# A change to a kernel

A Trainium2 kernel in Tile for eight cores. Each change is traced through the code before it is run; then its result is given, and at the end why.

## The inputs

From the reference program:

~~~python
kernel_name = 'mk_adaln_d1_jaxref_r4_916952'
~~~

The reference program's inputs, by name, type and shape, before any split over the cores:

~~~text
L0_attn_x: bfloat16 [2, 2048, 256]
L0_attn_ln1_w: bfloat16 [256]
L0_attn_ln1_b: bfloat16 [256]
L0_attn_q_w: bfloat16 [64, 256]
L0_attn_q_b: bfloat16 [64]
L0_attn_k_w: bfloat16 [64, 256]
L0_attn_k_b: bfloat16 [64]
L0_attn_v_w: bfloat16 [256, 256]
L0_attn_v_b: bfloat16 [256]
L0_attn_o_w: bfloat16 [256, 256]
L0_attn_o_b: bfloat16 [256]
L0_attn_ln2_w: bfloat16 [256]
L0_attn_ln2_b: bfloat16 [256]
L0_attn_f1_w: bfloat16 [1024, 256]
L0_attn_f1_b: bfloat16 [1024]
L0_attn_f2_w: bfloat16 [256, 1024]
L0_attn_f2_b: bfloat16 [256]
L0_ffn_gate_w: bfloat16 [8, 256]
L0_ffn_w1: bfloat16 [8, 1024, 256]
L0_ffn_b1: bfloat16 [8, 1024]
L0_ffn_w2: bfloat16 [8, 256, 1024]
L0_ffn_b2: bfloat16 [8, 256]
L0_c: bfloat16 [2, 256]
L0_wmod: bfloat16 [256, 1536]
~~~

## The kernel

This version passes the check below.

~~~python
from contextlib import ExitStack
from concourse import bass, mybir
BF = mybir.dt.bfloat16
F16 = mybir.dt.float16
F32 = mybir.dt.float32
I32 = mybir.dt.int32
U32 = mybir.dt.uint32
ALU = mybir.AluOpType
ACT = mybir.ActivationFunctionType
ENG = mybir.EngineType
ALL = ("core_a", "core_b", "hbm")
SHARE = {
    "w1n": ("raw", 4), "f1n": ("raw", 4), "ys": ("raw", 4), "f2n": ("raw", 4), "w2n": ("raw", 4),
    "cT0": ("raw", 4), "cT1": ("raw", 4),
    "ho": ("ho", 1), "pre": ("ho", 1), "h": ("xe", 2), "x": ("xe", 2), "xe": ("xe", 2), "x1": ("x1", 1), "xf": ("x1", 1),
    "fw": ("hs", 2), "hs": ("hs", 2), "w1T": ("pe", 2), "w2T": ("pe", 2), "pe": ("pe", 2),
    "wmod": ("wy", 1), "cmp0": ("wy", 1), "cmp1": ("xb", 1),
    "n0": ("n", 2), "hn": ("n", 2), "hn2": ("n", 2), "n3": ("n", 2),
    "xnT": ("xnT", 1), "x2T": ("xnT", 1), "eqk": ("eqk", 1), "posr": ("eqk", 1),
}
def input_shard_spec():
    return {
        "L0_attn_x": ("core_a", ("core_b", "hbm"), None),
        "L0_c": ("core_a", None),
        "L0_ffn_w1": (ALL, None, None),
        "L0_ffn_w2": (ALL, None, None),
    }
def kernel(tc, ins, outs):
    nc = tc.nc
    V, S, G, T = nc.vector, nc.scalar, nc.gpsimd, nc.tensor
    out = outs[0]
    def a(n):
        return ins["L0_attn_" + n]
    def f(n):
        return ins["L0_ffn_" + n]
    with tc.sbuf_pool(name="sb", bufs=1) as sb, tc.psum_pool(name="ps", bufs=1) as pp, ExitStack() as es:
        def tl(shape, dt, name, bufs=1):
            tag, bufs = SHARE.get(name, (name, bufs))
            return sb.tile(shape, dt, name=name, tag=tag, bufs=bufs)
        def pt(shape, dt, name, tag="ps", bufs=5):
            return pp.tile(shape, dt, name=name, tag=tag, bufs=bufs)
        kvall = tl([64, 8, 260], BF, "kvall")
        w1all = [tl([128, 8, 1024], BF, f"w1all{k}") for k in range(2)]
        w2all = tl([128, 8, 2048], BF, "w2all")
        oall = [tl([128, 8, 256], BF, f"oall{i}") for i in range(4)]
        cc = es.enter_context(
            tc.collective(
                replica_groups=[list(range(8))],
                shared_outs=[t[:] for t in [kvall, *w1all, w2all, *oall]],
                sems=7,
            )
        )
        es.enter_context(tc.manual_schedule(engines={ENG.PE, ENG.DVE, ENG.Activation, ENG.Pool}))
        ones = tl([128, 256], BF, "ones")
        V.memset(ones[:], 1.0)
        idb = tl([128, 128], BF, "idb")
        G.affine_select(out=idb[:], in_=ones[:, 0:128], pattern=[[-1, 128]], compare_op=ALU.is_equal, fill=0.0, base=0, channel_multiplier=1)
        eps = tl([128, 1], F32, "eps")
        V.memset(eps[:], 1e-5)
        one = tl([128, 1], F32, "one")
        V.memset(one[:], 1.0)
        warm = tl([128, 1], F32, "warm")
        S.activation(warm[:], eps[:], ACT.Tanh)
        neg1 = tl([128, 1], F32, "neg1")
        V.memset(neg1[:], -1.0)
        va6 = tl([6, 128], BF, "va6")
        qkb = tl([128, 128], BF, "qkb")
        V.memset(qkb[:], 0.0)
        V.memset(qkb[32:33, :], 1.0)
        vbo = tl([128, 256], BF, "vbo")
        V.memset(vbo[:], 0.0)
        vr = tl([128, 128], BF, "vr")
        V.memset(vr[:], 0.0)
        yls = [tl([128, 2, 1024], BF, f"yl{j}") for j in range(2)]
        V.memset(yls[0][:], 0.0)
        crow = tl([2, 128], BF, "crow")
        x = tl([128, 4, 256], BF, "x")
        xv = a("x")[0].rearrange("(i p) d -> p i d", p=128)
        wmod = tl([128, 2, 1536], BF, "wmod")
        wm = ins["L0_wmod"].rearrange("(k p) f -> p k f", p=128)
        qkn = tl([128, 256], BF, "qkn")
        wvn = tl([128, 2, 256], BF, "wvn")
        won = tl([128, 2, 256], BF, "won")
        w1n = tl([128, 8, 256], BF, "w1n")
        f1n = tl([128, 8, 256], BF, "f1n")
        f2n = tl([128, 2, 1024], BF, "f2n")
        w2n = tl([128, 2, 1024], BF, "w2n")
        rows = tl([1, 2, 256], BF, "rows")
        gwn = tl([8, 256], BF, "gwn")
        L = nc.sync.dma_start
        L(out=x[:, 0:2, :], in_=xv[:, 0:2, :])
        L(out=crow[:], in_=ins["L0_c"][:, :].rearrange("o (k p) -> (o k) p", p=128))
        L(out=x[:, 2:4, :], in_=xv[:, 2:4, :])
        L(out=wmod[:, :, 0:512], in_=wm[:, :, 0:512])
        L(out=w1n[:], in_=f("w1")[0].rearrange("(h p) d -> p h d", p=128))
        L(out=qkn[0:64, :], in_=a("q_w")[:, :])
        L(out=qkn[64:128, :], in_=a("k_w")[:, :])
        L(out=won[:], in_=a("o_w").rearrange("(k p) d -> p k d", p=128))
        L(out=wvn[:], in_=a("v_w").rearrange("(k p) d -> p k d", p=128))
        L(out=wmod[:, :, 512:1536], in_=wm[:, :, 512:1536])
        L(out=f1n[:], in_=a("f1_w").rearrange("(h p) d -> p h d", p=128))
        L(out=w2n[:], in_=f("w2")[0].rearrange("(k p) h -> p k h", p=128))
        L(out=f2n[:], in_=a("f2_w").rearrange("(k p) h -> p k h", p=128))
        def vec(dst, lo, n, src):
            G.dma_start(out=dst[lo : lo + n, :], in_=src.rearrange("(k p) -> k p", p=128))
        vec(va6, 0, 2, a("ln1_w"))
        vec(va6, 2, 2, a("ln1_b"))
        vec(va6, 4, 2, a("v_b"))
        G.dma_start(out=qkb[0:1, 0:64], in_=a("q_b").rearrange("(o p) -> o p", o=1))
        G.dma_start(out=qkb[0:1, 64:128], in_=a("k_b").rearrange("(o p) -> o p", o=1))
        G.dma_start(out=rows[:, 0, :], in_=a("o_b").rearrange("(o p) -> o p", o=1))
        G.dma_start(out=rows[:, 1, :], in_=a("f2_b").rearrange("(o p) -> o p", o=1))
        G.dma_start(out=gwn[:], in_=f("gate_w")[:, :])
        vec(vr, 88, 2, a("ln2_w"))
        vec(vr, 90, 2, a("ln2_b"))
        vec(vr, 92, 8, a("f1_b"))
        G.dma_start(out=vr[0:64, :], in_=f("b1").rearrange("e (h p) -> (e h) p", p=128))
        G.dma_start(out=vr[64:80, :], in_=f("b2").rearrange("e (h p) -> (e h) p", p=128))
        va = tl([128, 4, 260], BF, "va")
        G.memset(va[:, :, 256:260], 1.0)
        onesf = tl([128, 128], F32, "onesf")
        G.memset(onesf[:], 1.0)
        negm = tl([128, 128], F32, "negm")
        G.memset(negm[:], -1.0 / 256)
        idf = tl([128, 128], F32, "idf")
        G.affine_select(out=idf[:], in_=onesf[:], pattern=[[-1, 128]], compare_op=ALU.is_equal, fill=0.0, base=0, channel_multiplier=1)
        mask = tl([128, 3, 128], BF, "mask")
        G.memset(mask[:, 1, :], 1.0)
        for j in (0, 2):
            G.affine_select(out=mask[:, j, :], in_=ones[:, 0:128], pattern=[[1, 128]], compare_op=ALU.is_ge, fill=0.0, base=0, channel_multiplier=-1)
        pid = G.partition_id()
        wtab = tl([128, 8, 4], F32, "wtab")
        G.memset(wtab[:], 0.0)
        for p in (1, 2, 3, 5, 6, 7):
            G.memset(wtab[:, p, 0 : p % 4], 1.0)
        wsel = tl([128, 4], F32, "wsel")
        G.tensor_copy(wsel[:], wtab[:, bass.ds(pid, 1), :].rearrange("p o r -> p (o r)"))
        id2 = tl([64, 2, 64], BF, "id2")
        for j in range(2):
            G.tensor_copy(id2[:, j, :], idb[0:64, 0:64])
        wid = tl([64, 3, 128], BF, "wid")
        for r in range(3):
            G.tensor_scalar(out=wid[:, r, :], in0=id2[:].rearrange("p a b -> p (a b)"), scalar1=wsel[0:64, r : r + 1], scalar2=None, op0=ALU.mult)
        ust = tl([128, 128], BF, "ust")
        def stats(src, tiles, name):
            n = len(tiles)
            st = tl([128, n, 6], F32, name + "st")
            mv = tl([128, n, 2], F32, name + "mv")
            for j, i in enumerate(tiles):
                V.bn_stats(st[:, j, :], src[:, i, :])
            for j in range(n):
                V.bn_aggr(mv[:, j, :], st[:, j, :])
            return mv
        def rstd_sqrt(mv, name):
            n = mv.shape[1]
            sd = tl([128, n], F32, name + "sd")
            S.activation(sd[:], mv[:, :, 1], ACT.Sqrt, bias=eps[:])
            r = tl([128, n], F32, name + "r")
            V.reciprocal(out=r[:], in_=sd[:])
            return r, sd
        def rstd_newton(E, mv, name):
            n = mv.shape[1]
            v = tl([128, n], F32, name + "v")
            E.tensor_scalar(out=v[:], in0=mv[:, :, 1], scalar1=1e-5, scalar2=None, op0=ALU.add)
            y = tl([128, n], F32, name + "y0")
            E.tensor_scalar(out=y[:].bitcast(I32), in0=v[:].bitcast(I32), scalar1=-0.5, scalar2=float(0x5F3759DF), op0=ALU.mult, op1=ALU.add)
            for it in range(2):
                s = tl([128, n], F32, f"{name}s{it}")
                E.tensor_tensor(out=s[:], in0=y[:], in1=y[:], op=ALU.mult)
                c = tl([128, n], F32, f"{name}c{it}")
                y2 = tl([128, n], F32, f"{name}y{it + 1}")
                if E is V:
                    E.scalar_tensor_tensor(out=c[:], in0=s[:], scalar=-0.5, in1=v[:], op0=ALU.mult, op1=ALU.mult)
                    E.scalar_tensor_tensor(out=y2[:], in0=c[:], scalar=1.5, in1=y[:], op0=ALU.add, op1=ALU.mult)
                else:
                    E.tensor_tensor(out=c[:], in0=s[:], in1=v[:], op=ALU.mult)
                    E.tensor_scalar(out=c[:], in0=c[:], scalar1=-0.5, scalar2=1.5, op0=ALU.mult, op1=ALU.add)
                    E.tensor_tensor(out=y2[:], in0=c[:], in1=y[:], op=ALU.mult)
                y = y2
            return y
        def send(dst, src, s):
            cc.remote_dma_broadcast_einops(dst, src, remote_sem=cc.sems[s], repeat="R p f -> S p R f")
        def gt(shape, dt, name):
            return pt(shape, dt, name, tag="gp", bufs=3)
        def warm_pe(n, dep=None, tag="gp"):
            p = pt([128, 256], F32, "wp", tag=tag, bufs={"gp": 3, "ps": 5}[tag])
            d = ones[:, 0:128] if dep is None else dep
            for _ in range(n):
                T.matmul(p[0 : d.shape[1], :], d, ones[:], start=True, stop=True)
        def evac(E, dst, src):
            (E.copy if E is S else E.tensor_copy)(dst, src)
        def trans1q(E, src, dst, k, q):
            p = gt([128, 512], BF, "tp")
            for t in range(4):
                T.transpose(p[:, t * 128 : t * 128 + 128], src[:, q * 4 + t, k * 128 : k * 128 + 128], idb[:])
            evac(E, dst[:, q * 512 : q * 512 + 512], p[:])
        def trans2q(E, src, dst, q):
            p = gt([128, 2, 256], BF, "tp")
            for t in range(2):
                for k in range(2):
                    c = (q * 2 + t) * 128
                    T.transpose(p[:, t, k * 128 : k * 128 + 128], src[:, k, c : c + 128], idb[:])
            evac(E, dst[:, q * 512 : q * 512 + 512], p[:].rearrange("p t d -> p (t d)"))
        def norm1(E, src, dst, i, mv, j, r, nm=None):
            if E is S:
                S.activation(dst[:, i, :], src[:, i, :], ACT.Identity, bias=nm[:], scale=r[:, j : j + 1])
            else:
                V.tensor_scalar(out=dst[:, i, :], in0=src[:, i, :], scalar1=mv[:, j, 0:1], scalar2=r[:, j : j + 1], op0=ALU.subtract, op1=ALU.mult)
        def negmean(mv, j, r, name):
            nm = tl([128, 1], F32, name)
            V.scalar_tensor_tensor(out=nm[:], in0=mv[:, j, 0:1], scalar=-1.0, in1=r[:, j : j + 1], op0=ALU.mult, op1=ALU.mult)
            return nm
        def bc(t, n=2):
            return t.unsqueeze(1).to_broadcast([128, n, 256])
        A, B = (0, 1), (2, 3)
        hA, hB = slice(0, 2), slice(2, 4)
        cp = pt([128, 2], BF, "cp")
        T.transpose(cp[:], crow[:], idb[0:2, 0:2])
        kv0 = T.partition_id() // 4 * 4
        th = tl([128, 2], F32, "th")
        S.activation(th[:], cp[:], ACT.Tanh, scale=0.5)
        S.activation(warm[:], th[:, 0:1], ACT.Sqrt, scale=0.0)
        mv0A = stats(x, A, "l0A")
        ch = tl([128, 2], F32, "ch")
        V.tensor_scalar(out=ch[:], in0=cp[:], scalar1=0.5, scalar2=None, op0=ALU.mult)
        scc = tl([128, 2], BF, "scc")
        V.scalar_tensor_tensor(out=scc[:], in0=th[:], scalar=1.0, in1=ch[:], op0=ALU.add, op1=ALU.mult)
        warm_pe(3)
        mp = pt([128, 512], F32, "mp")
        for k in range(2):
            T.matmul(mp[:], scc[:, k : k + 1].to_broadcast([128, 128]), wmod[:, k, 0:512], start=(k == 0), stop=(k == 1))
        warm_pe(3)
        mv0B = stats(x, B, "l0B")
        r0A, _ = rstd_sqrt(mv0A, "l0A")
        n0 = tl([128, 4, 256], BF, "n0")
        norm1(V, x, n0, 0, mv0A, 0, r0A)
        norm1(V, x, n0, 1, mv0A, 1, r0A)
        r0B, _ = rstd_sqrt(mv0B, "l0B")
        norm1(V, x, n0, 2, mv0B, 0, r0B)
        sa = tl([128, 256], BF, "sa")
        ca1 = tl([128, 256], BF, "ca1")
        S.activation(ca1[:], mp[:, 256:512], ACT.Identity, bias=one[:])
        S.copy(sa[:], mp[:, 0:256])
        norm1(V, x, n0, 3, mv0B, 1, r0B)
        h = tl([128, 4, 256], BF, "h")
        V.tensor_tensor(out=n0[:, hA, :], in0=n0[:, hA, :], in1=bc(ca1[:]), op=ALU.mult)
        V.tensor_tensor(out=n0[:, hB, :], in0=n0[:, hB, :], in1=bc(ca1[:]), op=ALU.mult)
        V.tensor_tensor(out=h[:, hA, :], in0=n0[:, hA, :], in1=bc(sa[:]), op=ALU.add)
        V.tensor_tensor(out=h[:, hB, :], in0=n0[:, hB, :], in1=bc(sa[:]), op=ALU.add)
        w1T = tl([128, 2, 1024], BF, "w1T")
        for q in range(2):
            trans1q(S, w1n, w1T[:, 0, :], 0, q)
        send(w1all[0][:, :, 0:512], w1T[:, 0, 0:512], 1)
        wqp = pt([128, 2, 128], BF, "wqp")
        for k in range(2):
            T.transpose(wqp[:, k, :], qkn[:, k * 128 : k * 128 + 128], idb[:])
        wqk = tl([128, 2, 128], BF, "wqk")
        S.copy(wqk[:], wqp[:])
        wop = pt([128, 2, 256], BF, "wop")
        for k in range(2):
            for o in range(2):
                T.transpose(wop[:, k, o * 128 : o * 128 + 128], won[:, o, k * 128 : k * 128 + 128], idb[:])
        woT = tl([128, 2, 256], BF, "woT")
        S.copy(woT[:], wop[:])
        mv1A = stats(h, A, "l1A")
        warm_pe(4)
        wvp = pt([128, 2, 256], F32, "wvp")
        for k in range(2):
            for m in range(2):
                T.matmul(wvp[:, k, :], wvn[:, m, k * 128 : k * 128 + 128], woT[:, m, :], start=(m == 0), stop=(m == 1))
        vcp = pt([128, 6], BF, "vcp")
        T.transpose(vcp[:], va6[:], idb[0:6, 0:6])
        r1A, _ = rstd_sqrt(mv1A, "l1A")
        wov = tl([128, 2, 256], BF, "wov")
        S.copy(wov[:], wvp[:])
        hn = tl([128, 4, 256], BF, "hn")
        norm1(V, h, hn, 0, mv1A, 0, r1A)
        norm1(V, h, hn, 1, mv1A, 1, r1A)
        for q in range(2):
            trans1q(S, w1n, w1T[:, 1, :], 1, q)
        mv1B = stats(h, B, "l1B")
        v6 = tl([128, 6], F32, "v6")
        V.tensor_copy(v6[:], vcp[:])
        vcb = tl([128, 2], BF, "vcb")
        V.tensor_copy(vcb[:], vcp[:, 4:6])
        mcp = pt([128, 8], F32, "mcp")
        for j, c0 in enumerate((512, 640, 1280, 1408, 768, 896, 1024, 1152)):
            for k in range(2):
                T.matmul(mcp[:, j : j + 1], wmod[:, k, c0 : c0 + 128], scc[:, k : k + 1], start=(k == 0), stop=(k == 1))
        mcs = tl([128, 8], F32, "mcs")
        S.copy(mcs[:], mcp[:])
        r1B, sd1B = rstd_sqrt(mv1B, "l1B")
        nm1B = negmean(mv1B, 1, r1B, "l1Bnm")
        norm1(V, h, hn, 2, mv1B, 0, r1B)
        norm1(S, h, hn, 3, mv1B, 1, r1B, nm1B)
        S.activation(warm[:], hn[:, 3, 0:1], ACT.Exp, scale=0.0)
        warm_pe(3)
        vbp = pt([1, 256], F32, "vbp")
        for m in range(2):
            T.matmul(vbp[:], vcb[:, m : m + 1], woT[:, m, :], start=(m == 0), stop=(m == 1))
        V.tensor_copy(vbo[0:1, :], vbp[:])
        mc = tl([128, 8], F32, "mc")
        lo = tl([128, 4], F32, "lo")
        hi = tl([128, 4], F32, "hi")
        sg = tl([128, 4], F32, "sg")
        G.tensor_scalar(out=lo[:], in0=mcs[:, 0:4], scalar1=-0.25, scalar2=None, op0=ALU.min)
        G.tensor_scalar(out=hi[:], in0=mcs[:, 0:4], scalar1=0.25, scalar2=None, op0=ALU.max)
        G.tensor_scalar(out=sg[:], in0=mcs[:, 0:4], scalar1=0.0, scalar2=None, op0=ALU.is_ge)
        G.tensor_tensor(out=hi[:], in0=hi[:], in1=lo[:], op=ALU.subtract)
        G.tensor_tensor(out=hi[:], in0=hi[:], in1=sg[:], op=ALU.mult)
        G.tensor_tensor(out=mc[:, 0:4], in0=hi[:], in1=lo[:], op=ALU.add)
        G.tensor_copy(mc[:, 4:6], mcs[:, 4:6])
        G.tensor_scalar(out=mc[:, 6:8], in0=mcs[:, 6:8], scalar1=1.0, scalar2=None, op0=ALU.add)
        ga, gb, sb_, cb1 = mc[:, 0:2], mc[:, 2:4], mc[:, 4:6], mc[:, 6:8]
        def transposed(src, dst, tiles, w, b, E1):
            n = len(tiles) * 128
            c0 = tiles[0] * 128
            p = pt([128, 2, n], BF, "xtp")
            for k in range(2):
                for j, i in enumerate(tiles):
                    T.transpose(p[:, k, j * 128 : j * 128 + 128], src[:, i, k * 128 : k * 128 + 128], idb[:])
            for k in range(2):
                if k and E1 is S:
                    S.activation(dst[:, k, c0 : c0 + n], p[:, k, :], ACT.Identity, bias=b[:, k : k + 1], scale=w[:, k : k + 1])
                else:
                    V.tensor_scalar(out=dst[:, k, c0 : c0 + n], in0=p[:, k, :], scalar1=w[:, k : k + 1], scalar2=b[:, k : k + 1], op0=ALU.mult, op1=ALU.add)
        xnT = tl([128, 2, 512], BF, "xnT")
        transposed(hn, xnT, A, v6[:, 0:2], v6[:, 2:4], V)
        kp = gt([128, 4, 64], F32, "kp")
        T.matmul(kp[:], ones[:, 0:128], qkb[:, 64:128].unsqueeze(1).to_broadcast([128, 4, 64]), start=True, stop=False, skip_group_check=True)
        vps = [gt([128, 2, 256], F32, "vp") for _ in range(2)]
        def vbias(vp):
            T.matmul(vp[:], ones[:, 0:128], vbo[:].unsqueeze(1).to_broadcast([128, 2, 256]), start=True, stop=False, skip_group_check=True)
        transposed(hn, xnT, B, v6[:, 0:2], v6[:, 2:4], S)
        vbias(vps[0])
        def kmm(i):
            for k in range(2):
                T.matmul(kp[:, i, :], xnT[:, k, i * 128 : i * 128 + 128], wqk[:, k, 64:128], start=False, stop=(k == 1), skip_group_check=True)
        def vmm(i):
            for k in range(2):
                T.matmul(vps[i // 2][:, i % 2, :], xnT[:, k, i * 128 : i * 128 + 128], wov[:, k, :], start=False, stop=(k == 1), skip_group_check=True)
        for i in (0, 1):
            kmm(i)
        for i in (0, 1):
            vmm(i)
        for i in (2, 3):
            kmm(i)
        vbias(vps[1])
        for i in (2, 3):
            vmm(i)
        ek = tl([128, 4, 64], F32, "ek")
        k2 = tl([128, 4, 2, 64], BF, "k2")
        S.copy(va[:, 0, 0:256], vps[0][:, 0, :])
        V.tensor_copy(va[:, 1, 0:256], vps[0][:, 1, :])
        S.activation(ek[:], kp[:], ACT.Exp, bias=neg1[:])
        V.scalar_tensor_tensor(out=k2[:, :, 0, :], in0=ek[:], scalar=1.0, in1=kp[:], op0=ALU.min, op1=ALU.max)
        S.copy(va[:, 2, 0:256], vps[1][:, 0, :])
        V.tensor_copy(va[:, 3, 0:256], vps[1][:, 1, :])
        qp = pt([128, 256], F32, "qp")
        for hf in range(2):
            R = slice(hf * 64, hf * 64 + 64)
            T.matmul(qp[R, :], qkb[:, 0:64], ones[:], start=True, stop=False)
            for k in range(2):
                T.matmul(qp[R, :], wqk[:, k, 0:64], xnT[:, k, hf * 256 : hf * 256 + 256], start=False, stop=(k == 1))
        S.copy(k2[:, :, 1, :], k2[:, :, 0, :])
        kTp = pt([128, 4, 128], BF, "kTp")
        for i in range(4):
            T.transpose(kTp[:, i, :], k2[:, i, :, :].rearrange("p a b -> p (a b)"), idb[:])
        kvp = pt([64, 257], F32, "kvp")
        for i in range(4):
            T.matmul(kvp[:], k2[:, i, 0, :], va[:, i, 0:257], start=(i == 0), stop=(i == 3))
        kv = tl([64, 260], BF, "kv")
        V.memset(kv[:, 256:260], 0.0)
        V.tensor_copy(kv[:, 0:257], kvp[:])
        send(kvall[:], kv[:], 0)
        send(w1all[0][:, :, 512:1024], w1T[:, 0, 512:1024], 1)
        send(w1all[1][:], w1T[:, 1, :], 1)
        kT = tl([128, 256], BF, "kT")
        for hf in range(2):
            R = slice(hf * 64, hf * 64 + 64)
            V.tensor_copy(kT[R, :].rearrange("p (j t) -> p j t", j=2), kTp[R, hf * 2 : hf * 2 + 2, :])
        eq = tl([128, 256], F32, "eqk")
        S.activation(eq[:], qp[:], ACT.Exp, bias=neg1[:])
        qT = tl([128, 256], BF, "qT")
        V.scalar_tensor_tensor(out=qT[:], in0=eq[:], scalar=1.0, in1=qp[:], op0=ALU.min, op1=ALU.max)
        obp = gt([128, 2, 256], F32, "obp")
        T.matmul(obp[:], ones[0:1, 0:128], rows[:], start=True, stop=True)
        ob = tl([128, 2, 256], F32, "ob")
        S.copy(ob[:], obp[:])
        h0p = pt([128, 257], F32, "h0p")
        for i in range(2):
            T.matmul(h0p[:], k2[:, i, :, :].rearrange("p a b -> p (a b)"), va[:, i, 0:257], start=(i == 0), stop=(i == 1))
        h0 = tl([128, 257], BF, "h0")
        S.copy(h0[:], h0p[:])
        ho = tl([128, 4, 256], F32, "ho")
        for i in range(4):
            G.tensor_tensor(out=ho[:, i, :], in0=h[:, i, :], in1=ob[:, 0, :], op=ALU.add)
        sT = []
        for hf in range(2):
            R = slice(hf * 64, hf * 64 + 64)
            sp = gt([128, 384], F32, "sp")
            T.matmul(sp[:, 0:256], kT[R, 0:128], qT[R, 0:256], start=True, stop=True)
            T.matmul(sp[:, 256:384], kT[R, 128:256], qT[R, 128:256], start=True, stop=True)
            s_ = tl([128, 384], BF, f"sT{hf}")
            V.tensor_tensor(out=s_[:], in0=sp[:], in1=mask[:].rearrange("p a b -> p (a b)"), op=ALU.mult)
            sT.append(s_)
        gtp = pt([128, 2, 8], BF, "gtp")
        for k in range(2):
            T.transpose(gtp[:, k, :], gwn[:, k * 128 : k * 128 + 128], idb[0:8, 0:8])
        gT = tl([128, 2, 8], F32, "gT")
        S.copy(gT[:], gtp[:])
        gap = gt([128, 256], F32, "gap")
        for k in range(2):
            T.matmul(gap[:, k * 128 : k * 128 + 128], mc[:, k : k + 1].to_broadcast([128, 128]), idf[:], start=True, stop=True)
        gar = tl([128, 256], F32, "gar")
        S.copy(gar[:], gap[:])
        w2T = tl([128, 2048], BF, "w2T")
        trans2q(S, w2n, w2T, 0)
        trans2q(V, w2n, w2T, 1)
        nps = []
        for i in range(4):
            hf, j = i // 2, i % 2
            R = slice(hf * 64, hf * 64 + 64)
            np_ = pt([128, 257], F32, "nump")
            T.matmul(np_[:], sT[hf][:, j * 128 : j * 128 + 128], va[:, hf * 2, 0:257], start=True, stop=False)
            if j:
                T.matmul(np_[:], sT[hf][:, 256:384], va[:, i, 0:257], start=False, stop=False)
            if hf:
                T.matmul(np_[:], qT[R, j * 128 : j * 128 + 128], h0[R, :], start=False, stop=False)
            nps.append(np_)
        gS = tl([128, 2, 8], F32, "gS")
        for k in range(2):
            G.tensor_scalar(out=gS[:, k, :], in0=gT[:, k, :], scalar1=cb1[:, k : k + 1], scalar2=None, op0=ALU.mult)
        xb = tl([128, 4, 256], F32, "xb")
        xbr = tl([128, 256], F32, "xbr")
        G.tensor_tensor(out=xbr[:], in0=gar[:], in1=ob[:, 1, :], op=ALU.mult)
        fw = tl([128, 4160], BF, "fw")
        f1T = fw[:, 0:2048].rearrange("p (k h) -> p k h", k=2)
        f2T = fw[:, 2048:4160].rearrange("p (t d) -> p t d", t=8)
        vrp = gt([128, 128], BF, "vrp")
        T.transpose(vrp[:], vr[:], idb[:])
        vc = tl([128, 128], F32, "vc")
        S.copy(vc[:], vrp[:])
        trans2q(S, w2n, w2T, 2)
        trans2q(V, w2n, w2T, 3)
        send(w2all[:], w2T[:], 2)
        gad = tl([128, 2, 128], BF, "gad")
        for k in range(2):
            S.activation(gad[:, k, :], idb[:], ACT.Identity, scale=mc[:, k : k + 1])
        S.activation(warm[:], vc[:, 0:1], ACT.Sqrt, scale=0.0)
        for i in range(4):
            G.tensor_tensor(out=xb[:, i, :], in0=x[:, i, :], in1=xbr[:], op=ALU.add)
        cc.wait_inc(cc.sems[0], 16, acquire=[kvall[:]])
        cc.wait_inc(cc.sems[1], 48, acquire=[w1all[0][:], w1all[1][:]])
        pfp = pt([128, 257], F32, "pfp")
        for r in range(3):
            T.matmul(pfp[:], wid[:, r, :], kvall[:, bass.ds(kv0 + r, 1), 0:257].rearrange("p o f -> p (o f)"), start=(r == 0), stop=(r == 2))
        pf = tl([128, 257], BF, "pf")
        V.tensor_copy(pf[:], pfp[:])
        for i in range(4):
            hf, j = i // 2, i % 2
            R = slice(hf * 64, hf * 64 + 64)
            T.matmul(nps[i][:], qT[R, j * 128 : j * 128 + 128], pf[R, :], start=False, stop=True)
        x1 = tl([128, 4, 256], F32, "x1")
        den = tl([128, 4], F32, "den")
        def den1(i):
            V.tensor_scalar(out=den[:, i : i + 1], in0=nps[i][:, 256:257], scalar1=1e-6, scalar2=None, op0=ALU.add)
        def rec1(i):
            V.reciprocal(out=den[:, i : i + 1], in_=den[:, i : i + 1])
        def x11(i):
            V.scalar_tensor_tensor(out=x1[:, i, :], in0=nps[i][:, 0:256], scalar=den[:, i : i + 1], in1=ho[:, i, :], op0=ALU.mult, op1=ALU.add)
        hn2 = tl([128, 4, 256], BF, "hn2")
        x2T = tl([128, 2, 512], BF, "x2T")
        den1(0), den1(1), rec1(0), rec1(1), x11(0), x11(1)
        for q in range(2):
            for k in range(2):
                trans1q(S, f1n, f1T[:, k, :], k, q)
        cc.wait_inc(cc.sems[2], 16, acquire=[w2all[:]])
        def gate2(E, q):
            p = gt([128, 2, 256], F32, "tp")
            for t in range(2):
                for k in range(2):
                    c = (q * 2 + t) * 128
                    T.matmul(p[:, t, k * 128 : k * 128 + 128], f2n[:, k, c : c + 128], gad[:, k, :], start=True, stop=True)
            evac(E, f2T[:, q * 2 : q * 2 + 2, 0:256], p[:])
        mv2A = stats(x1, A, "l2A")
        den1(2), den1(3), rec1(2), rec1(3)
        gsp = gt([128, 2, 8], F32, "gsp")
        for k in range(2):
            T.matmul(gsp[:, 0, :], negm[:], gS[:, k, :], start=(k == 0), stop=(k == 1))
        for k in range(2):
            T.matmul(gsp[:, 1, :], sb_[:, k : k + 1].to_broadcast([128, 128]), gT[:, k, :], start=(k == 0), stop=(k == 1))
        gsc = tl([128, 2, 8], F32, "gsc")
        V.tensor_copy(gsc[:], gsp[:])
        gC = tl([128, 2, 8], F32, "gC")
        gaC = tl([128, 2, 8], BF, "gaC")
        for k in range(2):
            G.tensor_tensor(out=gC[:, k, :], in0=gsc[:, 0, :], in1=gS[:, k, :], op=ALU.add)
        for k in range(2):
            G.tensor_scalar(out=gaC[:, k, :], in0=gC[:, k, :], scalar1=mc[:, k : k + 1], scalar2=None, op0=ALU.mult)
        r2A, sd2A = rstd_sqrt(mv2A, "l2A")
        S.activation(warm[:], sd2A[:, 0:1], ACT.Gelu, scale=0.0)
        norm1(V, x1, hn2, 0, mv2A, 0, r2A)
        norm1(V, x1, hn2, 1, mv2A, 1, r2A)
        gate2(V, 0)
        warm_pe(8)
        transposed(hn2, x2T, A, vc[:, 88:90], vc[:, 90:92], V)
        x11(2), x11(3)
        mv2B = stats(x1, B, "l2B")
        r2B = rstd_newton(V, mv2B, "l2B")
        norm1(V, x1, hn2, 2, mv2B, 0, r2B)
        norm1(V, x1, hn2, 3, mv2B, 1, r2B)
        pre = tl([128, 4, 256], F32, "pre")
        for i in range(4):
            G.tensor_tensor(out=pre[:, i, :], in0=x1[:, i, :], in1=gar[:], op=ALU.mult)
            G.tensor_tensor(out=pre[:, i, :], in0=pre[:, i, :], in1=xb[:, i, :], op=ALU.add)
        G.affine_select(out=ust[:], in_=ones[:, 0:128], pattern=[[1, 128]], compare_op=ALU.is_gt, fill=0.0, base=0, channel_multiplier=-1)
        iota8 = tl([128, 8], F32, "iota8")
        G.iota(iota8[:], pattern=[[1, 8]], base=0, channel_multiplier=0, allow_small_or_imprecise_dtypes=True)
        slotid = tl([128, 4], F32, "slotid")
        G.iota(slotid[:], pattern=[[128, 4]], base=0, channel_multiplier=1, allow_small_or_imprecise_dtypes=True)
        iota1 = tl([128, 512], F16, "iota1")
        G.iota(iota1[:], pattern=[[1, 512]], base=1, channel_multiplier=0, allow_small_or_imprecise_dtypes=True)
        x2 = tl([128, 4, 256], F32, "x2")
        n3 = tl([128, 4, 256], BF, "n3")
        xf = tl([128, 2, 2, 2, 128], F32, "xf")
        lg = tl([128, 4, 8], F32, "lg")
        mx = tl([128, 4, 8], F32, "mx")
        mi = tl([128, 4, 8], U32, "mi")
        mif = tl([128, 4, 2], F32, "mif")
        m12 = tl([128, 4, 2, 8], BF, "m12")
        yp, gls = {}, {}
        def f1mm(hf, t):
            gp = gt([128, 256], F32, "gp")
            for k in range(2):
                T.matmul(gp[:], f1T[:, k, t * 128 : t * 128 + 128], x2T[:, k, hf * 256 : hf * 256 + 256], start=(k == 0), stop=(k == 1))
            gls[t] = gl = tl([128, 256], BF, "gl", bufs=4)
            S.activation(gl[:], gp[:], ACT.Gelu, bias=vc[:, 92 + t : 93 + t])
        def f2mm(hf, t):
            for j in range(2):
                if t == 0:
                    yp[hf, j] = pt([128, 264], F32, "yp")
                T.matmul(yp[hf, j][:], gls[t][:, j * 128 : j * 128 + 128], f2T[:, t, :], start=(t == 0), stop=(t == 7), skip_group_check=True)
        def addx2(hf):
            for j in range(2):
                V.tensor_tensor(out=x2[:, hf * 2 + j, :], in0=yp[hf, j][:, 0:256], in1=pre[:, hf * 2 + j, :], op=ALU.add)
        def xftrans(hf, E):
            p = pt([128, 2, 2, 128], F32, "xfp")
            for j in range(2):
                for k in range(2):
                    T.transpose(p[:, j, k, :], pre[:, hf * 2 + j, k * 128 : k * 128 + 128], idf[:])
            for j in range(2):
                evac(E, xf[:, hf, j, :, :], p[:, j, :, :])
        def logits(hf):
            for j in range(2):
                for k in range(2):
                    T.matmul(yp[hf, j][:, 256:264], xf[:, hf, j, k, :], gC[:, k, :], start=False, stop=False, skip_group_check=True)
        def top2(hf, r3):
            tiles = (A, B)[hf]
            for j, i in enumerate(tiles):
                V.scalar_tensor_tensor(out=lg[:, i, :], in0=yp[hf, j][:, 256:264], scalar=r3[:, j : j + 1], in1=gsc[:, 1, :], op0=ALU.mult, op1=ALU.add)
            for i in tiles:
                V.max(mx[:, i, :], lg[:, i, :])
            for i in tiles:
                V.max_index(mi[:, i, :], mx[:, i, :], lg[:, i, :])
            R = (hA, hB)[hf]
            V.tensor_copy(mif[:, R, :], mi[:, R, 0:2])
            V.tensor_tensor(
                out=m12[:, R, :, :],
                in0=iota8[:].unsqueeze(1).unsqueeze(1).to_broadcast([128, 2, 2, 8]),
                in1=mif[:, R, :].unsqueeze(3).to_broadcast([128, 2, 2, 8]),
                op=ALU.is_equal,
            )
        f1mm(0, 0)
        fgp = pt([128, 8, 8], F32, "fgp")
        for t in range(8):
            for k in range(2):
                T.matmul(fgp[:, t, :], f2n[:, k, t * 128 : t * 128 + 128], gaC[:, k, :], start=(k == 0), stop=(k == 1))
        f1mm(0, 1)
        S.copy(f2T[:, :, 256:264], fgp[:])
        V.memset(yls[1][:], 0.0)
        gb2 = tl([128, 8, 2], F32, "gb2")
        G.tensor_tensor(out=gb2[:], in0=vc[:, 64:80].rearrange("p (e k) -> p e k", k=2), in1=gb.unsqueeze(1).to_broadcast([128, 8, 2]), op=ALU.mult)
        for t in range(2, 10):
            if t < 8:
                f1mm(0, t)
            if t in (2, 3, 5):
                gate2(S, {2: 1, 3: 2, 5: 3}[t])
            f2mm(0, t - 2)
            if t == 8:
                xftrans(0, V)
        transposed(hn2, x2T, B, vc[:, 88:90], vc[:, 90:92], V)
        logits(0)
        addx2(0)
        mv3A = stats(x2, A, "l3A")
        r3A = rstd_newton(V, mv3A, "l3A")
        for t in range(10):
            if t < 8:
                f1mm(1, t)
            if t >= 2:
                f2mm(1, t - 2)
            if t == 3:
                xftrans(1, V)
            if t == 6:
                logits(1)
        top2(0, r3A)
        norm1(V, x2, n3, 0, mv3A, 0, r3A)
        norm1(V, x2, n3, 1, mv3A, 1, r3A)
        S.activation(warm[:], gls[7][:, 0:1], ACT.Sqrt, scale=0.0)
        warm_pe(8)
        addx2(1)
        mv3B = stats(x2, B, "l3B")
        r3B, _ = rstd_sqrt(mv3B, "l3B")
        warm_pe(8, n3[:, 0, 0:128])
        top2(1, r3B)
        for j in range(2):
            norm1(S, x2, n3, 2 + j, mv3B, j, r3B, negmean(mv3B, j, r3B, f"l3Bnm{j}"))
        dl = tl([128, 4], F32, "dl")
        g12 = tl([128, 2, 4], F32, "g12")
        warm_pe(8)
        zero8 = tl([128, 8], F32, "zero8")
        V.memset(zero8[:], 0.0)
        bs = tl([128, 2, 9], F32, "bs")
        V.memset(bs[:], 0.0)
        rkp = pt([128, 5, 2, 8], F32, "rkp")
        mflat = m12[:].rearrange("p i c e -> p i (c e)")
        rflat = rkp[:].rearrange("p i c e -> p i (c e)")
        T.matmul(rflat[:, 0:4, :], ust[:], mflat, start=True, stop=False, skip_group_check=True)
        for i in range(4):
            T.matmul(rflat[:, i + 1 : 5, :], ones[:, 0:128], mflat[:, i : i + 1, :].to_broadcast([128, 4 - i, 16]), start=False, stop=False, skip_group_check=True)
            T.matmul(rkp[:, :, 1, :], ones[:, 0:128], m12[:, i, 0:1, :].to_broadcast([128, 5, 8]), start=False, stop=(i == 3), skip_group_check=True)
        slots = tl([128, 8], I32, "slots")
        V.tensor_scalar(out=slots[:], in0=rkp[:, 4, 1, :], scalar1=1.0, scalar2=None, op0=ALU.max)
        rk2 = tl([128, 4, 2, 8], F32, "rk2")
        V.scalar_tensor_tensor(out=rk2[:], in0=rkp[:, 0:4, :, :], scalar=1.0, in1=m12[:], op0=ALU.add, op1=ALU.mult)
        G.tensor_tensor(out=dl[:], in0=mx[:, :, 1], in1=mx[:, :, 0], op=ALU.subtract)
        S.activation(dl[:], dl[:], ACT.Tanh, scale=0.5)
        G.tensor_scalar(out=g12[:, 0, :], in0=dl[:], scalar1=-0.5, scalar2=0.5, op0=ALU.mult, op1=ALU.add)
        G.tensor_scalar(out=g12[:, 1, :], in0=dl[:], scalar1=0.5, scalar2=0.5, op0=ALU.mult, op1=ALU.add)
        rk = tl([128, 4, 8], F32, "rk")
        V.tensor_tensor(out=rk[:], in0=rk2[:, :, 0, :], in1=rk2[:, :, 1, :], op=ALU.add)
        warm_pe(12)
        WHY = "sums of 0/1 masks over this core's 512 tokens, each token choosing two different experts"
        shp = {}
        regv = {}
        for eng, nm, et in ((T, "t", ENG.PE), (V, "v", ENG.DVE), (S, "s", ENG.Activation)):
            _, cv = nc.values_load_multi_w_load_instructions(slots[0:1, :], engines=[et], min_val=1, max_val=512, skip_runtime_bounds_check_because=WHY)
            regs = [eng.shape_register(e) for e in range(8)]
            for q in range(2):
                eng.move_shape(regs[q * 4 : q * 4 + 4], [[(1, cv[q * 4 + j])] for j in range(4)])
            shp[nm] = regs
        cmp_ = [tl([128, 2, 1024], BF, f"cmp{c}") for c in range(2)]
        cT = [tl([128, 4, 512], BF, f"cT{c}") for c in range(2)]
        posr = tl([128, 2, 512], F16, "posr")
        pos = tl([128, 4, 2], F16, "pos")
        pes, xes, hss, pys = {}, {}, {}, {}
        def sr(ap, nm, e):
            return ap.shape_from_register(shp[nm][e])
        def onehot(e):
            pes[e] = pe = tl([128, 4, 512], BF, "pe")
            for i in range(4):
                V.tensor_scalar(out=sr(pe[:, i, :], "v", e), in0=sr(iota1[:], "v", e), scalar1=rk[:, i, e : e + 1], scalar2=None, op0=ALU.is_equal)
        def gather(e):
            xes[e] = xe = tl([128, 2, 512], BF, "xe", bufs=2)
            for d in range(2):
                px = pt([128, 512], F32, "px")
                for i in range(4):
                    T.matmul(sr(px[:], "t", e), n3[:, i, d * 128 : d * 128 + 128], sr(pes[e][:, i, :], "t", e), start=(i == 0), stop=(i == 3))
                if d == 0:
                    V.tensor_scalar(out=sr(xe[:, d, :], "v", e), in0=sr(px[:], "v", e), scalar1=cb1[:, d : d + 1], scalar2=sb_[:, d : d + 1], op0=ALU.mult, op1=ALU.add)
                else:
                    S.activation(sr(xe[:, d, :], "s", e), sr(px[:], "s", e), ACT.Identity, bias=sb_[:, d : d + 1], scale=cb1[:, d : d + 1])
        def hidden(e, t):
            if t == 0:
                hss[e] = tl([128, 8, 512], BF, "hs")
            hs = hss[e]
            ph = pt([128, 512], F32, "ph")
            for k in range(2):
                T.matmul(sr(ph[:], "t", e), w1all[k][:, e, t * 128 : t * 128 + 128], sr(xes[e][:, k, :], "t", e), start=(k == 0), stop=(k == 1))
            b = vc[:, e * 8 + t : e * 8 + t + 1]
            if t % 2 == 0:
                V.tensor_scalar(out=sr(hs[:, t, :], "v", e), in0=sr(ph[:], "v", e), scalar1=b, scalar2=0.0, op0=ALU.add, op1=ALU.max)
            else:
                S.activation(sr(hs[:, t, :], "s", e), sr(ph[:], "s", e), ACT.Relu, bias=b)
        def output(e, j):
            d = j // 4
            if j % 4 == 0:
                pys[e, d] = pt([128, 512], F32, "py", tag="gp", bufs=3)
            py = pys[e, d]
            for t in (j % 4 * 2, j % 4 * 2 + 1):
                T.matmul(sr(py[:], "t", e), w2all[:, e, t * 256 + d * 128 : t * 256 + d * 128 + 128], sr(hss[e][:, t, :], "t", e), start=(t == 0), stop=(t == 7))
            if j % 4 == 3:
                S.activation(sr(yls[e % 2][:, d, 0:512], "s", e), sr(py[:], "s", e), ACT.Identity, bias=gb2[:, e, d : d + 1], scale=gb[:, d : d + 1])
        def compact(e, E1):
            yl = yls[e % 2]
            V.tensor_copy(cmp_[0][:, :, bass.ds(base[V][8 + e], 512)], yl[:, :, 0:512])
            E1.tensor_copy(cmp_[1][:, :, bass.ds(base[E1][16 + e], 512)], yl[:, :, bass.ds(base[E1][e], 512)])
        def combiner(j):
            G.tensor_scalar(out=cT[j % 2][:, j // 2, :], in0=posr[:, j % 2, :], scalar1=slotid[:, j // 2 : j // 2 + 1], scalar2=None, op0=ALU.is_equal)
        onehot(0)
        onehot(1)
        gather(0)
        rks = tl([128, 5, 2, 8], F32, "rks")
        V.tensor_copy(rks[:], rkp[:])
        for c in range(2):
            V.tensor_tensor_scan(out=bs[:, c, 1:9], data0=rks[:, 4, c, :], data1=zero8[:], initial=0.0, op0=ALU.add, op1=ALU.add)
        vals = tl([128, 3, 8], I32, "vals")
        off = tl([128, 2, 8], F32, "off")
        pm = tl([128, 4, 2, 8], F32, "pm")
        vf = tl([128, 3, 8], F32, "vf")
        G.tensor_copy(vf[:, 0, :], rks[:, 4, 0, :])
        G.tensor_copy(vf[:, 1, :], bs[:, 0, 0:8])
        G.tensor_tensor(out=vf[:, 2, :], in0=bs[:, 1, 0:8], in1=bs[:, 0, 0:8], op=ALU.subtract)
        G.tensor_copy(vals[:], vf[:])
        G.tensor_copy(off[:, 0, :], bs[:, 0, 0:8])
        G.tensor_tensor(out=off[:, 1, :], in0=bs[:, 1, 0:8], in1=bs[:, 0, 1:9], op=ALU.subtract)
        G.tensor_tensor(out=pm[:], in0=rks[:, 0:4, :, :], in1=off[:].unsqueeze(1).to_broadcast([128, 4, 2, 8]), op=ALU.add)
        G.tensor_tensor(out=pm[:], in0=pm[:], in1=m12[:], op=ALU.mult)
        base = {}
        def bases(E, eng):
            _, base[E] = nc.values_load_multi_w_load_instructions(vals[0:1, :, :].rearrange("p a e -> p (a e)"), engines=[eng], min_val=0, max_val=512, skip_runtime_bounds_check_because=WHY)
        bases(G, ENG.Pool)
        for e in range(-1, 8):
            for t in range(8):
                if e + 1 < 8:
                    hidden(e + 1, t)
                if e >= 0:
                    output(e, t)
                if t == 3:
                    if e + 2 < 8:
                        gather(e + 2)
                    if e >= 1:
                        compact(e - 1, G if e < 7 else V)
            if e + 3 < 8:
                onehot(e + 3)
            if e == -1:
                pos32 = tl([128, 4, 2], F32, "pos32")
                V.tensor_reduce(out=pos32[:], in_=pm[:], axis=mybir.AxisListType.X, op=ALU.add)
                V.tensor_copy(pos[:], pos32[:])
                bases(V, ENG.DVE)
                for c in range(2):
                    pp_ = pt([128, 512], F32, "posp")
                    for i in range(4):
                        T.matmul(pp_[:, i * 128 : i * 128 + 128], pos[:, i, c : c + 1].to_broadcast([128, 128]), idb[:], start=True, stop=True)
                    S.copy(posr[:, c, :], pp_[:])
            if e < 7:
                combiner(e + 1)
        warm_pe(8, tag="ps")
        compact(7, V)
        ys = tl([128, 2, 4, 256], BF, "ys")
        for c in range(2):
            for s in range(4):
                tp = pt([128, 256], BF, "tp")
                for d in range(2):
                    T.transpose(tp[:, d * 128 : d * 128 + 128], cmp_[c][:, d, s * 128 : s * 128 + 128], idb[:])
                (S.copy if s % 2 else V.tensor_copy)(ys[:, c, s, :], tp[:])
        for i in range(4):
            ab = [pt([128, 256], F32, "ab") for c in range(2)]
            for c in range(2):
                for s in range(4):
                    T.matmul(ab[c][:], cT[c][:, s, i * 128 : i * 128 + 128], ys[:, c, s, :], start=(s == 0), stop=(s == 3))
            o1 = tl([128, 256], F32, "o1", bufs=2)
            V.scalar_tensor_tensor(out=o1[:], in0=ab[0][:], scalar=g12[:, 0, i : i + 1], in1=x2[:, i, :], op0=ALU.mult, op1=ALU.add)
            o2 = tl([128, 256], BF, f"o2{i}")
            V.scalar_tensor_tensor(out=o2[:], in0=ab[1][:], scalar=g12[:, 1, i : i + 1], in1=o1[:], op0=ALU.mult, op1=ALU.add)
            send(oall[i][:], o2[:], 3 + i)
        ov = out.rearrange("b n d -> (b n) d").rearrange("(r i p) d -> p i r d", r=8, p=128)
        for i in range(4):
            cc.wait_inc(cc.sems[3 + i], 16, acquire=[oall[i][:]])
            (nc.sync if i % 2 == 0 else nc.scalar).dma_start(out=ov[:, i, :, :], in_=oall[i][:])
~~~

## The check

Each version is built for the chip and then run in the instruction-level simulator with its race detector on. The run must end, and the outputs must be finite and agree with the reference within bounds. A version can fail by a data race, a semaphore race, a deadlock, NaN or inf, wrong values, a read of memory that it has not written, or a refusal by the build. The simulator fills memory that was never written with NaN and refuses most reads of bytes that still belong to an earlier tile. Tile gives a tile its slot at its first write; tiles of one tag take their slots in the order in which the code first writes them, while other ready work may be reordered; a deadlock over slots is found when the kernel is built.

## Change 1, to the kernel above

~~~diff
--- before.py
+++ after.py
@@ -1,5 +1,6 @@
 from contextlib import ExitStack
 from concourse import bass, mybir
+from concourse.libnrt import PhysicalAddress, get_dma_mask_from_physical, logical_to_physical_core_id
 BF = mybir.dt.bfloat16
 F16 = mybir.dt.float16
 F32 = mybir.dt.float32
@@ -754,6 +755,7 @@
                 for d in range(2):
                     T.transpose(tp[:, d * 128 : d * 128 + 128], cmp_[c][:, d, s * 128 : s * 128 + 128], idb[:])
                 (S.copy if s % 2 else V.tensor_copy)(ys[:, c, s, :], tp[:])
+        o2s = {}
         for i in range(4):
             ab = [pt([128, 256], F32, "ab") for c in range(2)]
             for c in range(2):
@@ -761,10 +763,22 @@
                     T.matmul(ab[c][:], cT[c][:, s, i * 128 : i * 128 + 128], ys[:, c, s, :], start=(s == 0), stop=(s == 3))
             o1 = tl([128, 256], F32, "o1", bufs=2)
             V.scalar_tensor_tensor(out=o1[:], in0=ab[0][:], scalar=g12[:, 0, i : i + 1], in1=x2[:, i, :], op0=ALU.mult, op1=ALU.add)
-            o2 = tl([128, 256], BF, f"o2{i}")
+            o2s[i] = o2 = tl([128, 256], BF, f"o2{i}")
             V.scalar_tensor_tensor(out=o2[:], in0=ab[1][:], scalar=g12[:, 1, i : i + 1], in1=o1[:], op0=ALU.mult, op1=ALU.add)
-            send(oall[i][:], o2[:], 3 + i)
+        for arm in tc.SwitchCoreId([ENG.Pool]):
+            rank = arm.logical % 8
+            phys = logical_to_physical_core_id(arm.logical - rank, arm.node_id_4, trn_type="TRN2")
+            pa = PhysicalAddress.from_phys(phys)
+            for i in range(4):
+                cc.remote_dma(
+                    oall[i][:, rank, :],
+                    o2s[i][:],
+                    remote_sem=cc.sems[3 + i],
+                    pid=pa.pnc,
+                    routing_id=pa.rid,
+                    dma_engine_mask=get_dma_mask_from_physical(arm.pa.phys, phys),
+                )
         ov = out.rearrange("b n d -> (b n) d").rearrange("(r i p) d -> p i r d", r=8, p=128)
         for i in range(4):
-            cc.wait_inc(cc.sems[3 + i], 16, acquire=[oall[i][:]])
+            cc.wait_inc(cc.sems[3 + i], 96, acquire=[oall[i][:]])
             (nc.sync if i % 2 == 0 else nc.scalar).dma_start(out=ov[:, i, :, :], in_=oall[i][:])
~~~

### Trace

1. Hunks, in order.
   - Import: three names from `concourse.libnrt` (`PhysicalAddress`, `get_dma_mask_from_physical`, `logical_to_physical_core_id`).
   - `o2s = {}`: a Python dict, no memory.
   - `o2s[i] = o2 = tl([128, 256], BF, f"o2{i}")`: same tile, same tags `o20`..`o23`, one buffer each. `send(oall[i][:], o2[:], 3 + i)` is removed; it touched `oall[0..3]` on all cores and semaphores 3..6.
   - `for arm in tc.SwitchCoreId([ENG.Pool])`: one arm per core on the Pool queue. Each arm issues four `cc.remote_dma` calls from `o2s[i][:]` to `oall[i][:, rank, :]`, semaphores 3..6.
   - `cc.wait_inc(cc.sems[3 + i], 16, ...)` becomes 96, for i = 0..3. The store of `oall[i]` to `ov` is unchanged.

2. Sources. Can a remote DMA read `o2s[i]` before it is written, or after its slot is reused? The writer is `V.scalar_tensor_tensor(out=o2[:], in0=ab[1][:], ...)` for the same i, traced before the switch. The dict maps 0..3 to four tiles with four different tags, none of them in `SHARE`, so no later tile takes their slots. The read is a Pool-side instruction on a tracked tile, so Tile gives it a dependency on the Vector write. `o1` alternates between two buffers, as before. The sources hold the right data.

3. Shapes. `oall[i]` is `[128, 8, 256]` BF, so `oall[i][:, rank, :]` is `[128, 256]`, matching `o2s[i]`, `[128, 256]` BF. Rank runs 0..7: rank 0 gives columns 0..255 of the flattened 2048, rank 3 gives 768..1023, rank 7 gives 1792..2047. In bounds, and disjoint between senders. The final view `(r i p) d -> p i r d` puts r where rank indexes, so the slot order is right for a receiver that gets all eight writes. SBUF use does not grow.

4. Destination core, by hand, from `rank = arm.logical % 8` and `logical_to_physical_core_id(arm.logical - rank, ...)`.
   - Arm 0: rank 0, target 0 - 0 = 0.
   - Arm 1: rank 1, target 1 - 1 = 0.
   - Arm 4: rank 4, target 4 - 4 = 0.
   - Arm 7: rank 7, target 7 - 7 = 0.

   `replica_groups=[list(range(8))]` has a single group of logical cores 0..7, so every arm names logical core 0. `pid=pa.pnc` and `routing_id=pa.rid` both come from that `phys`. The loop inside an arm runs over i, not over destinations. So the all-to-all exchange has become a gather onto core 0.

5. Count on core 0. Is 96 reachable there? In the passing code each send on eight cores is waited for as 16, and the three sends on semaphore 1 as 48, so one broadcast gives 2 per sender at a receiver. The new call carries `dma_engine_mask=get_dma_mask_from_physical(arm.pa.phys, phys)`, and its increment plausibly follows the number of engines in the mask. A total of 96 over eight senders averages 12, which would fit four senders at 16 and four at 8. The body of that function is not printed, so the sum cannot be confirmed. It is taken here as the intended total. The Trainium skill's DMA page says a completion semaphore is raised by engines that finish independently, so only the full total proves that all data has landed. If 96 is that full total, core 0's acquire is sound.

6. Count on cores 1..7. Who raises semaphores 3..6 there? The removed `send` used `repeat="R p f -> S p R f"` and reached every core. After the change, the remaining users of `cc.sems` are `send(kvall[:], ..., 0)`, three sends on 1, `send(w2all[:], ..., 2)`, and the new `remote_dma` calls on 3..6. By step 4 those all signal at core 0. On core 5, say, semaphore 3 receives nothing from core 0, from core 7, or from its own arm, since arm 5 targets 0 as well. It stays at 0.

7. Is the wait restricted to core 0? The closing loop is
   `cc.wait_inc(cc.sems[3 + i], 96, acquire=[oall[i][:]])`
   followed by the `dma_start`. It is indented outside the `for arm in tc.SwitchCoreId` body, and no condition on the core surrounds it. Every core runs it.
   - i = 0: core 0 waits for 96 and goes on. Core 1 waits for 96 with the value at 0, and the `nc.sync` store of `oall[0]` waits behind the acquire.
   - i = 1: core 1 is in the same state on semaphore 4, with the store on the `nc.scalar` queue.
   - i = 3: the same on semaphore 6.

   No later instruction raises these semaphores, because the loop is the end of the kernel. Could a remote signal be addressed by the local core's view, so that each sender also counts locally? The only semaphore named is `remote_sem`, paired with `pid` and `routing_id` of core 0; no printed line gives a local increment. Cores 1..7 never end, whatever the schedule.

8. Would the build refuse first? The Pool queue issues the DMAs from SBUF to SBUF with no cast and no PSUM operand, and `o2` and `oall` are both BF. `oall` is among `shared_outs`, so it is a permitted remote target. `cc.remote_dma` and `tc.SwitchCoreId` are builder calls not printed in full; nothing visible breaks their arguments. Whether the builder compares a semaphore's sends with its waits per core is not visible either. A refusal remains a smaller possibility.

9. Races at core 0. Could a fast core's write into `oall[i]` meet an earlier use of it? Nothing before the final loop reads or writes `oall`; the tiles have their own tags. The eight writes go to eight separate rank slices, and the store reads only after the acquire. No conflict, provided that 96 is the full total. If the true total exceeded 96, the wait could be met early, but cores 1..7 would still stop.

10. Pool ordering. The four remote DMAs now sit inside an arm, after all four `o2` tiles; Tile schedules such a block as a unit. Does anything before them on Pool depend on their completion? The earlier Pool work (`combiner`, `compact`) feeds the final matmuls and reads nothing from `oall`. No cycle arises inside one core.

11. Weighing. The sources, shapes and slices hold, and core 0 probably finishes. The fault that is certain on the printed lines is the unguarded wait for 96 on seven cores that no sender signals. It ranks above a build check on the new calls and above an unconfirmed mask total, which would itself most likely end in a hang if too small. The forecast is a hang at the final waits on cores 1 to 7.

Verdict before the run: it deadlocks (chance of passing: 14 in 100).

### Result

The version deadlocked.

~~~text
concourse.bass_interp.DeadlockException: Deadlock detected!
 Core 7 deadlocked waiting for Sem104 (collective_3_88), sem=0 is_ge 96 in instruction I-9400
 Core 7 deadlocked waiting for Sem105 (collective_4_88), sem=0 is_ge 96 in instruction I-9398
~~~

## Why change 1 failed

Another version passed the same check. Against the failing version:

~~~diff
--- before.py
+++ after.py
@@ -765,7 +765,8 @@
             V.scalar_tensor_tensor(out=o1[:], in0=ab[0][:], scalar=g12[:, 0, i : i + 1], in1=x2[:, i, :], op0=ALU.mult, op1=ALU.add)
             o2s[i] = o2 = tl([128, 256], BF, f"o2{i}")
             V.scalar_tensor_tensor(out=o2[:], in0=ab[1][:], scalar=g12[:, 1, i : i + 1], in1=o1[:], op0=ALU.mult, op1=ALU.add)
-        for arm in tc.SwitchCoreId([ENG.Pool]):
+        ov = out.rearrange("b n d -> (b n) d").rearrange("(r i p) d -> p i r d", r=8, p=128)
+        for arm in tc.SwitchCoreId([ENG.Pool, ENG.SP, ENG.Activation]):
             rank = arm.logical % 8
             phys = logical_to_physical_core_id(arm.logical - rank, arm.node_id_4, trn_type="TRN2")
             pa = PhysicalAddress.from_phys(phys)
@@ -778,7 +779,7 @@
                     routing_id=pa.rid,
                     dma_engine_mask=get_dma_mask_from_physical(arm.pa.phys, phys),
                 )
-        ov = out.rearrange("b n d -> (b n) d").rearrange("(r i p) d -> p i r d", r=8, p=128)
-        for i in range(4):
-            cc.wait_inc(cc.sems[3 + i], 96, acquire=[oall[i][:]])
-            (nc.sync if i % 2 == 0 else nc.scalar).dma_start(out=ov[:, i, :, :], in_=oall[i][:])
+            if rank == 0:
+                for i in range(4):
+                    cc.wait_inc(cc.sems[3 + i], 96, acquire=[oall[i][:]])
+                    (nc.sync if i % 2 == 0 else nc.scalar).dma_start(out=ov[:, i, :, :], in_=oall[i][:])
~~~

On cores 1 to 7 nothing ever raises semaphores 3 to 6. In each arm the target is `logical_to_physical_core_id(arm.logical - rank, ...)` with `rank = arm.logical % 8`. For arm 7 that is 7 - 7 = 0, so all eight arms send to logical core 0.

The removed `send` had pushed to every core: 2 from each of 8 senders gave the 16 that the passing kernel awaits. After the change the loop outside the switch still runs everywhere, with `cc.wait_inc(cc.sems[3 + i], 96, acquire=[oall[i][:]])`. That call executes nothing itself; the `dma_start` reading `oall[i]` carries the wait. Core 7 therefore stops at 0 against 96 on collective_3 and collective_4. These are likely the first `nc.sync` and first `nc.scalar` stores, with the i = 2 and 3 stores queued behind them.

The repair adds `ENG.SP, ENG.Activation` to the switch, moves `ov` ahead of it, and puts announcement and store under `if rank == 0:`. This cures it: the other cores neither store `oall` nor announce 96 in their arms. The announcement had to go too, because the end of a Tile kernel waits for every announced count; after the switch the join pads the arms that announced less up to the largest count.

The rule comes from the code and message: a count must be raised on the core that awaits it. A chip would hang too (not run); the Trainium skill's page on debugging hangs names unsatisfiable semaphore waits as a usual cause.

The trace in hindsight. The forecast was right. Steps 4, 6 and 7 decided it: every arm's target is 0, core 7's counts stay at 0, and no guard surrounds the final loop. Step 7 is loose where it lets a core wait at `cc.wait_inc` itself: the call only declares the count, and the store that reads `oall[i]` and the end of the kernel do the waiting. Step 5 took 96 as core 0's intended total, since the mask function's body is not printed; its split of four senders at 16 and four at 8 is a guess. Step 8 left builder checks open. The result settles that the failing version builds. The passing version keeps the same calls, masks and 96 on core 0, so the count is reachable there in the simulator, and the possible excess raised in step 9 was not reported; the exact split stays unshown.

To carry over. When an all-core broadcast is replaced by remote DMAs to one core, work out the target for each arm and check that every core still announcing a count has a sender, even where nothing there reads the buffer. The announcement and its reader belong only on the receiving core.
